# A change to a kernel

A Trainium2 kernel in raw Bass. Each change is traced through the code before it is run; then its result is given, and at the end why.

## The inputs

The reference program's inputs, by name, type and shape:

~~~text
x: float32 [16, 128, 128]
ctx_1024: float32 [16, 128, 128]
fside_Bx16xSxS2_0: float32 [16, 16, 128, 128]
L0_xattn_Wq: float32 [128, 128]
L0_xattn_bq: float32 [128]
L0_xattn_Wk: float32 [128, 128]
L0_xattn_bk: float32 [128]
L0_xattn_Wv: float32 [128, 128]
L0_xattn_bv: float32 [128]
L0_xattn_Wo: float32 [128, 128]
L0_xattn_bo: float32 [128]
L0_ffn_ln1_g: float32 [128]
L0_ffn_ln1_b: float32 [128]
L0_ffn_ln2_g: float32 [128]
L0_ffn_ln2_b: float32 [128]
L0_ffn_wq: float32 [128, 128]
L0_ffn_bq: float32 [128]
L0_ffn_wk: float32 [128, 128]
L0_ffn_bk: float32 [128]
L0_ffn_wv: float32 [128, 128]
L0_ffn_bv: float32 [128]
L0_ffn_wo: float32 [128, 128]
L0_ffn_bo: float32 [128]
L0_ffn_gate_w: float32 [128, 8]
L0_ffn_gate_b: float32 [8]
L0_ffn_w1: float32 [8, 128, 512]
L0_ffn_b1: float32 [8, 512]
L0_ffn_w2: float32 [8, 512, 128]
L0_ffn_b2: float32 [8, 128]
~~~

## The kernel

This version passes the check below. Parts that the changes do not touch are left out, as marked.

~~~python
import numpy as np
from contextlib import ExitStack
import concourse.bass as bass
from concourse import mybir
B, S, D = 16, 128, 128
NH, HD = 16, 8
E, F = 8, 512
FC = F // 128
EPS = 1e-5
SCALE = HD ** -0.5
G = 4
NG = NH // G
PAIR = 2 * S
NPAIR = B // 2
UNROLL = 4
NT = 3
ROWS = NT * NT * HD
KROWS = 96
VC = 32
# ... lines 20 to 25 stand in the diff
    if not isinstance(value, int) or value > 0:
        eng.wait_ge(sem, value)
        if apart is not None and not isinstance(value, int):
            eng.sem_inc(apart, 1)
class Step:
    def __init__(self, eng, layer, t):
        fixed = isinstance(t, int)
        snap = (lambda v: v) if fixed else eng.snap
        self.layer, self.t = layer, t
# ... lines 35 to 39 left out
    def group(self, k, g):
        return self.groups + (B * NG * self.layer + k * NG + g)
    def maxuse(self, k, g):
        return self.maxes + (B * PERM_M * (self.layer - 1) + k * PERM_M + g)
    def pair(self, j):
        return self.t * 2 + (NPAIR * self.layer + j)
# ... lines 46 to 52 stand in the diff
        def sb(name, shape, dt=f32):
            return ctx.enter_context(nc.sbuf_tensor(name, shape, dt))
        def sem(name):
            return ctx.enter_context(nc.semaphore(name))
        x_sb = sb("x_sb", [128, B, D])
        y_sb = sb("y_sb", [128, B, D])
        xn = sb("xn", [128, 2, 2, D])
# ... lines 60 to 63 left out
        ctx_in = sb("ctx_in", [128, 2, 2, D])
        hT = sb("hT", [128, 2, 2, PAIR])
        qk = sb("qk", [128, 2, PAIR])
        rest = sb("rest", [128, 2, PAIR])
        parts = sb("parts", [128, 2, NT, 2, PAIR], bf16)
# ... lines 69 to 74 stand in the diff
        maxT = sb("maxT", [128, 2, 128], bf16)
        outT = sb("outT", [128, 2, NG * S])
        rowsum_inv = sb("rowsum_inv", [128, NH])
        att = sb("att", [128, D])
        attT = sb("attT", [128, S])
# ... lines 80 to 89 left out
        cols = sb("cols", [128, 8])
        xbq_scaled = sb("xbq_scaled", [128, 1])
        rows = sb("rows", [128, 4, D])
        gate_w = sb("gate_w", [128, E])
# ... lines 94 to 102 stand in the diff
        is_best = sb("is_best", [128, B, E])
        expert_no = sb("expert_no", [128, E])
# ... lines 105 to 111 stand in the diff
        mbk = [ctx.enter_context(nc.psum_tensor(f"max_bank{i}", [128, G * S], f32)) for i in range(2)]
# ... lines 113 to 118 stand in the diff
        s_x = sem("x_loaded")
        s_w = sem("weights_loaded")
        s_moe = sem("expert_weights_loaded")
# ... lines 122 to 125 left out
        s_out = sem("out_stored")
        s_pool_const = sem("pool_constants")
# ... lines 128 to 133 left out
        s_xn = sem("xn_ready")
        s_t = sem("transposed")
        s_hT = sem("hT_ready")
        s_qkp = sem("qk_products")
        s_qk = sem("qk_ready")
        s_hi = sem("high_parts")
        s_r1 = sem("first_rest")
        s_mid = sem("middle_parts")
        s_lo = sem("low_parts")
        s_resbias = sem("residual_biased")
        s_vp = sem("v_products")
# ... lines 145 to 148 left out
        s_mparts = sem("max_parts")
        s_e = sem("scores_ready")
# ... lines 151 to 157 left out
        s_atr = sem("attention_transposed")
        s_attT = sem("attT_ready")
        s_oproj = sem("out_projected")
# ... lines 161 to 174 stand in the diff
                st = Step(eng, layer, t)
                for k in range(UNROLL):
                    slot(st, k, last)
# ... lines 178 to 183 stand in the diff
            sp.dma_start(x_sb[:, 0:4, :], xr[:, 0:4, :]).then_inc(s_x, 16)
            sp.dma_start(x_sb[:, 4:B, :], xr[:, 4:B, :]).then_inc(s_x, 16)
            for k in wx:
                sp.dma_start(wx[k][:], a["w_" + k]).then_inc(s_w, 16)
            sp.dma_start(wxo[:].rearrange("p d n -> p (d n)"),
                         bass.AP(tensor=a["w_xo"].tensor, offset=a["w_xo"].offset,
                                 ap=[[0, TQ], [HD * D, TR], [1, HD * D]])).then_inc(s_w, 16)
            sp.dma_start(cols[:], a["cols"]).then_inc(s_w, 16)
# ... lines 192 to 222 left out
            def load_ctx(first, i, pair_no):
                wait(sp, s_t, pair_no - 1)
                sp.dma_start(ctx_in[:, i, :, :],
                             a["ctx"][bass.ds(first, 2)].rearrange("b s d -> s b d")).then_inc(s_ctx[i], 16)
            sp.wait_ge(s_dve_const, 1)
            for layer in (SELF, CROSS, FFN):
                z = Step(sp, layer, 0)
                if layer == CROSS:
                    for n in range(3):
                        load_bias(n, z.batch(n), n, 0)
                    for j in range(2):
                        load_ctx(2 * j, j, z.pair(j))
# ... lines 235 to 242 stand in the diff
                def slot(st, k, last):
                    j = k // 2
                    if layer == CROSS and not (last and k >= 1):
                        load_bias(st.first + (k + 3), st.batch(k + 3), (k + 3) % 4, 0)
                    if k % 2 == 0:
                        if not (last and j == 1):
                            read_stack(layer, st.turn(j + 1), (j + 1) % 2, st.pair(j + 1))
                        if not last:
                            if layer == CROSS:
# ... lines 252 to 262 stand in the diff
            nc.gpsimd.memset(minus_half[:], -0.5).then_inc(s_pool_const, 1)
            nc.gpsimd.memset(causal[:], 0.0).then_inc(s_pool_const, 1)
            nc.gpsimd.memset(pick[:], 0.0).then_inc(s_pool_const, 1)
            nc.gpsimd.memset(in_block[:], 1.0).then_inc(s_pool_const, 1)
            pool.wait_ge(s_pool_const, 5)
            nc.gpsimd.affine_select(out=ident[:], in_=ident[:], compare_op=ALU.not_equal, fill=1.0, base=0,
                                    pattern=[[-1, 128]], channel_multiplier=1).then_inc(s_pool_const, 1)
            nc.gpsimd.affine_select(out=causal[:], in_=causal[:], compare_op=ALU.is_ge, fill=MASKED, base=0,
                                    pattern=[[1, S]], channel_multiplier=-1).then_inc(s_pool_const, 1)
            nc.gpsimd.affine_select(out=pick[:], in_=pick[:], compare_op=ALU.not_equal, fill=1.0, base=0,
                                    pattern=[[-1, NH], [0, S]], channel_multiplier=1).then_inc(s_pool_const, 1)
            nc.gpsimd.affine_select(out=in_block[:], in_=in_block[:], compare_op=ALU.is_ge, fill=0.0, base=0,
                                    pattern=[[-TR, TQ]], channel_multiplier=1).then_inc(s_pool_const, 1)
            pool.wait_ge(s_pool_const, 9)
            nc.gpsimd.affine_select(out=in_block[:], in_=in_block[:], compare_op=ALU.is_ge, fill=0.0, base=TR - 1,
                                    pattern=[[TR, TQ]], channel_multiplier=-1).then_inc(s_pool_const, 1)
            nc.gpsimd.affine_select(out=pick[:], in_=pick[:], compare_op=ALU.not_equal, fill=1.0, base=-NH,
# ... lines 280 to 285 stand in the diff
                nc.gpsimd.tensor_scalar(vareps[:], meanvar[:, :, 1], EPS, None, ALU.add).then_inc(s_ve, 1)
                wait(pool, s_ve, norm_no + 1)
                nc.gpsimd.tensor_tensor(rstd[:], vareps[:], minus_half[:], ALU.pow).then_inc(s_rstd, 1)
            def norm_no(st, j):
                return st.pair(j) if st.layer < FFN else (st.t * 4 + (2 * NPAIR + 2 * j))
            def start_pair(st, j):
# ... lines 292 to 294 left out
                if st.layer != SELF:
# ... lines 296 to 298 left out
                    for s in range(2):
                        r = res[:, st.first + (2 * j + s), :]
                        last = nc.gpsimd.tensor_tensor(r, r, row, ALU.add)
# ... lines 302 to 315 left out
            for layer in (SELF, CROSS, FFN):
# ... lines 317 to 323 left out
                def slot(st, k, last):
# ... lines 325 to 327 left out
                    if k % 2 == 1:
                        if layer == SELF and not (last and j == 1):
                            self_values(st, j + 1)
# ... lines 331 to 341 stand in the diff
                return nc.tensor.matmul(o, lhsT, rhs, start=start, stop=stop, **kw)
            def tr(o, src, stop=True):
                return nc.tensor.matmul(o, src, ident[:], start=True, stop=stop, is_transpose=True)
            def transposes(st, j):
                i = j % 2
                wait(pe, s_xn, st.pair(j) * 2 + 2)
                if st.layer == SELF:
                    wait(pe, s_r1, st.pair(j))
# ... lines 350 to 357 left out
            def qk_products(st, j):
                i, key_side = j % 2, 1 if st.layer == CROSS else 0
                wq, wk = ("xq", "xk") if st.layer == CROSS else ("fq", "fk")
                wait(pe, s_hT, st.pair(j) + 1 - NPAIR)
                mm(pb[:, 0:PAIR], wx[wq][:], hT[:, i, 0, :])
                mm(pb[:, PAIR:2 * PAIR], wx[wk][:], hT[:, i, key_side, :]).then_inc(s_qkp, 1)
            def v_products(st, j):
                i, key_side = j % 2, 1 if st.layer == CROSS else 0
                wv = wx["xv" if st.layer == CROSS else "fv"]
                for s in range(2):
                    last = mm(pb[:, s * S:(s + 1) * S], hT[:, i, key_side, s * S:(s + 1) * S], wv[:])
                last.then_inc(s_vp, 1)
            def score_maxes(st, k, g):
                wait(pe, s_mfree, st.maxuse(k, g) + (1 - 2 + MFREE_CREDIT))
                if g == 0:
                    wait(pe, s_stack[k // 2 % 2], st.turn(k // 2) * READS + READS)
                i, s, bank = k // 2 % 2, k % 2, mbk[(k * PERM_M + g) % 2]
                for h in range(G):
                    last = mm(bank[:, h * S:(h + 1) * S],
                              stack[:, i, 0, g * G + h, s * S:(s + 1) * S], stack[:, i, 1, g * G + h, s * S:(s + 1) * S])
                last.then_inc(s_mp, 1)
            def max_transposed(st, k):
                wait(pe, s_mparts, st.batch(k) + (1 - B))
                wait(pe, s_mfree, st.maxuse(k, NG) + (1 - 2 + MFREE_CREDIT))
                bank = mbk[(k * PERM_M + NG) % 2]
                nc.tensor.transpose(bank[:].bitcast(bf16)[:, 0:128], maxparts[:], identb[:]).then_inc(s_mp, 1)
# ... lines 384 to 419 left out
            def attention_transposed(st, k):
                wait(pe, s_att, st.batch(k) + 1)
                tr(fb[:, 0:S], att[:]).then_inc(s_atr, 1)
            def out_projected(st, k):
# ... lines 424 to 429 left out
                else:
                    wait(pe, s_attT, st.batch(k) + (1 - 2 * B))
# ... lines 432 to 438 stand in the diff
            for layer in (SELF, CROSS, FFN):
                z = Step(pe, layer, 0)
                full = layer != SELF
                for j in range(2):
                    if layer == CROSS and j == 0:
                        pe.wait_ge(s_r1, NPAIR)
                    if layer == FFN and j == 0:
                        pe.wait_ge(s_v, 2 * B)
# ... lines 447 to 449 left out
                    if full:
                        qk_products(z, j)
                        wait(pe, s_qk, z.pair(j) + 1 - NPAIR)
                    if full and j == 0:
                        v_products(z, 0)
                if full:
# ... lines 456 to 530 stand in the diff
                i = j % 2
                wait(act, s_t, st.pair(j) + 1)
                wait(act, s_vp, st.pair(j) - NPAIR - 1)
                if st.layer == CROSS:
                    nc.scalar.copy(hT[:, i, :, :].rearrange("p a k -> p (a k)"), pb[:]).then_inc(s_hT, 1)
                else:
                    nc.scalar.activation(hT[:, i, 0, :], pb[:, 0:PAIR], ACT.Identity,
                                         bias=cols[:, 5:6], scale=cols[:, 4:5]).then_inc(s_hT, 1)
# ... lines 539 to 558 left out
            def middle_parts(st, j):
                i, n = j % 2, 1 if st.layer == SELF else 2
                wait(act, s_r1, st.pair(j) + 1)
                nc.scalar.copy(parts[:, i, 1, 0:n, :], rest[:, 0:n, :]).then_inc(s_mid, 1)
            def exponentials(st, k, g):
                wait(act, s_e, st.group(k, g) + 1)
                wait(act, s_pv, st.group(k, g) + (1 - 4 + PV_CREDIT))
                nc.scalar.activation(probs[:, g, :], sbk[g % 2][:], ACT.Exp,
                                     scale=1.0 if st.layer == CROSS else SCALE).then_inc(s_p, 1)
            def take_out(st, k):
                wait(act, s_pv, st.group(k, NG) + PV_CREDIT)
                wait(act, s_otr, st.batch(k) + (1 - 2 + OTR_CREDIT))
                nc.scalar.copy(outT[:, k % 2, :], obk[k % 2][:]).then_inc(s_oevac, 1)
            def take_attT(st, k):
                wait(act, s_atr, st.batch(k) + (1 - 2 * B))
# ... lines 574 to 579 stand in the diff
                full = layer != SELF
                for j in range(2):
                    if full:
                        take_hT(z, j)
# ... lines 584 to 628 stand in the diff
            nc.vector.memset(vaug[:], 0.0).then_inc(s_chain, 1)
# ... lines 630 to 643 stand in the diff
            def row_stats(src, no):
                wait(dve, s_rstd, no, s_apart_dve)
                for s in range(2):
                    last = nc.vector.bn_stats(stats[:, s, :], src(s))
                last.then_inc(s_stats, 1)
                wait(dve, s_stats, no + 1, s_apart_dve)
                for s in range(2):
                    nc.vector.bn_aggr(meanvar[:, s, :], stats[:, s, :]).then_inc(s_mv, 1)
            def normalise(dst, src, no, sem_done):
                wait(dve, s_mv, no * 2 + 2)
                wait(dve, s_rstd, no + 1)
                for s in range(2):
                    nc.vector.tensor_scalar(dst(s), src(s), meanvar[:, s, 0:1], rstd[:, s:s + 1],
                                            ALU.subtract, ALU.mult).then_inc(sem_done, 1)
# ... lines 658 to 661 left out
            def xn_rows(j):
                return lambda s: xn[:, j % 2, s, :]
# ... lines 664 to 687 left out
            def take_values(st, j):
                wait(dve, s_vp, st.pair(j) + 1 - NPAIR)
                wait(dve, s_pv, (st.pair(j) * 2 - 2) * NG + PV_CREDIT)
                row = rows[:, 0 if st.layer == CROSS else 2, :]
                for s in range(2):
                    nc.vector.tensor_tensor(vaug[:, (2 * j + s) % UNROLL, :, 0:HD],
                                            pb[:, s * S:(s + 1) * S].rearrange("p (h d) -> p h d", d=HD),
                                            row.rearrange("p (h d) -> p h d", d=HD), ALU.add).then_inc(s_v, 1)
# ... lines 696 to 710 left out
            def max_parts(st, k):
                wait(dve, s_mfree, st.maxuse(k, NG) + MFREE_CREDIT)
                nc.vector.tensor_scalar(maxparts[:, 0:NH], rowmax[:], -1.0, None, ALU.mult).then_inc(s_mhi, 1)
                wait(dve, s_mhi, st.batch(k) + (1 - B))
                nc.vector.scalar_tensor_tensor(out=maxparts[:, NH:2 * NH], in0=rowmax[:], scalar=-1.0,
                                               in1=maxparts[:, 0:NH], op0=ALU.mult,
                                               op1=ALU.subtract).then_inc(s_mparts, 1)
# ... lines 718 to 750 left out
            for layer in (SELF, CROSS, FFN):
# ... lines 752 to 755 left out
                for j in range(2):
# ... lines 757 to 760 left out
                    if full and j == 0:
                        take_values(z, 0)
                if full:
                    for g in range(NG):
# ... lines 765 to 834 stand in the diff
    g = {k: np.ascontiguousarray(v) for k, v in inputs.items()}
    x_ = lambda n: g["L0_xattn_" + n]
    f_ = lambda n: g["L0_ffn_" + n]
    arrays = {
        "x": g["x"], "ctx": g["ctx_1024"], "bias": g["fside_Bx16xSxS2_0"],
        "w_xq": x_("Wq").T, "w_xk": x_("Wk").T, "w_xv": x_("Wv").T, "w_xo": x_("Wo").T,
        "w_fq": f_("wq"), "w_fk": f_("wk"), "w_fv": f_("wv"), "w_fo": f_("wo"),
        "cols": np.stack([x_("bq"), x_("bk"), f_("bq"), f_("bk"), f_("ln1_g"), f_("ln1_b"),
# ... lines 843 to 849 stand in the diff
    aps = {k: nc.dram_tensor("in_" + k, v.shape, mybir.dt.from_np(v.dtype), kind="ExternalInput").ap()
           for k, v in arrays.items()}
    out = nc.dram_tensor("out", (B, S, D), mybir.dt.float32, kind="ExternalOutput").ap()
# ... lines 853 to 855 left out
~~~

## The check

Each version is built for the chip and then run in the instruction-level simulator with its race detector on. The run must end, and the outputs must be finite and agree with the reference within bounds. A version can fail by a data race, a semaphore race, a deadlock, NaN or inf, wrong values, a read of memory that it has not written, or a refusal by the build. The simulator fills memory that was never written with NaN and refuses most reads of bytes that still belong to an earlier tile.

## Change 1, to the kernel above

~~~diff
--- before.py
+++ after.py
@@ -20,6 +20,10 @@
 MASKED = -1e30
 TR = D // HD
 TQ = S // TR
+TILE = 128
+NTILES = B * S // TILE + E - 1
+TBUF = 4
+WIDTH = 2 * D + 1
 SELF, CROSS, FFN = 0, 1, 2
 PERM_M = NG + 1
 def wait(eng, sem, value, apart=None):
@@ -46,7 +50,7 @@
     def turn(self, j):
         return self.t + (NPAIR // 2 * self.layer + j // 2)
 def build(nc, a, out):
-    f32, bf16 = mybir.dt.float32, mybir.dt.bfloat16
+    f32, bf16, i32 = mybir.dt.float32, mybir.dt.bfloat16, mybir.dt.int32
     ALU, ACT, AX = mybir.AluOpType, mybir.ActivationFunctionType, mybir.AxisListType
     ctx = ExitStack()
     with ctx:
@@ -69,6 +73,7 @@
         stack = sb("stack", [KROWS, 2, 2, NH, PAIR], bf16)
         vaug = sb("vaug", [128, UNROLL, NH, VC])
         bias_in = sb("bias_in", [128, 4, NH, S])
+        rows_out = bias_in[:].rearrange("p a h k -> p (a h k)")[:, 0:B * WIDTH].rearrange("p (b w) -> p b w", w=WIDTH)
         probs = sb("probs", [128, NG, G * S])
         rowmax = sb("rowmax", [128, NH])
         maxparts = sb("maxparts", [128, 128], bf16)
@@ -94,9 +99,8 @@
         gate_b = sb("gate_b", [128, E])
         w1 = sb("w1", [128, E, F])
         w2 = sb("w2", [128, E, FC, D])
-        b1 = sb("b1", [128, E, FC])
-        b2 = sb("b2", [1, E, D])
-        ones_row = sb("ones_row", [1, S])
+        b1_rows = sb("b1_rows", [128, E, F])
+        b2_rows = sb("b2_rows", [128, E, D])
         hn2T = sb("hn2T", [128, B * S])
         logits = sb("logits", [128, B, E])
         best = sb("best", [128, B])
@@ -105,7 +109,23 @@
         place = sb("place", [128, B, E])
         first_best = sb("first_best", [128, B])
         onehot = sb("onehot", [128, B, E])
-        mid = sb("mid", [128, 2, FC, S])
+        before = sb("before", [128, 128])
+        ones = sb("ones", [128, 128])
+        prefix = sb("prefix", [128, 2, B // 2 + B, E])
+        tile_ends = sb("tile_ends", [128, B])
+        over_end = sb("over_end", [128, E, B])
+        starts = sb("starts", [128, 2, E // 2 + E])
+        place_in = sb("place_in", [128, B, E])
+        position = sb("position", [128, B])
+        position_i = sb("position_i", [128, B], i32)
+        tile_no = sb("tile_no", [128, NTILES])
+        started = sb("started", [1, NTILES, E])
+        tile_expert = sb("tile_expert", [1, NTILES])
+        tile_expert_i = sb("tile_expert_i", [1, NTILES], i32)
+        filler = sb("filler", [128, WIDTH])
+        tile_in = vaug[:].rearrange("p b h c -> p (b h c)")[:, 0:TBUF * WIDTH].rearrange("p (b w) -> p b w", w=WIDTH)
+        hn2T_tile, moe = xn[:, 0, :, :], xn[:, 1, :, :]
+        mid, midT = probs[:, 0:2, :], probs[:, 2:4, :]
         pb = ctx.enter_context(nc.psum_tensor("prep_bank", [128, 512], f32))
         fb = ctx.enter_context(nc.psum_tensor("finish_bank", [128, 512], f32))
         sbk = [ctx.enter_context(nc.psum_tensor(f"score_bank{i}", [128, G * S], f32)) for i in range(2)]
@@ -113,6 +133,7 @@
         obk = [ctx.enter_context(nc.psum_tensor(f"out_bank{i}", [128, NG * S], f32)) for i in range(2)]
         scratch = nc.dram_tensor("parts_scratch", (2, 2, NT, HD, NH, PAIR), bf16, kind="Internal").ap()
         row_elems = NH * PAIR
+        routed = nc.dram_tensor("routed_rows", (NTILES * TILE, WIDTH), f32, kind="Internal").ap()
         WRITES, READS = 2 * NT * 16, (NT + 1) * 16
         s_apart_dve = sem("waited_apart_dve")
         s_apart_pool = sem("waited_apart_pool")
@@ -161,14 +182,27 @@
         s_res = sem("residual_done")
         s_g = sem("gate_products")
         s_hn2 = sem("hn2T_ready")
-        s_rr = sem("residuals_summed")
+        s_copied = sem("rows_copied")
+        s_rr = sem("rows_summed")
         s_chain = sem("gate_chain")
+        s_onehot = sem("choices_ready")
+        s_rank = sem("rank_products")
+        s_route = sem("positions_ready")
+        s_fill = sem("filler_written")
+        s_routed = sem("rows_routed")
+        s_tile = [sem(f"tile_loaded{i}") for i in range(TBUF)]
+        s_stored = [sem(f"tile_stored{i}") for i in range(TBUF)]
+        s_xT = sem("tile_transposed")
+        s_tT = sem("hn2T_tile_ready")
         s_up = sem("hidden_products")
-        s_mid2 = sem("hidden_ready")
+        s_mid2 = sem("hidden_biased")
+        s_midp = sem("hidden_transposed")
+        s_midT = sem("midT_ready")
         s_dn = sem("expert_output")
-        s_acc = sem("expert_added")
+        s_moe_out = sem("moe_ready")
+        s_sum = sem("tile_summed")
         P_CREDIT, PV_CREDIT, OEV_CREDIT, OTR_CREDIT, RES_CREDIT, MFREE_CREDIT = 2, 4, 2, 2, 1, 2
-        DN_CREDIT, ACC_CREDIT = 2, 2
+        SUM_CREDIT, COPY_CREDIT = 1, 1
         block = ctx.enter_context(nc.Block())
         def steps(eng, layer, slot):
             def body(t, last):
@@ -178,6 +212,15 @@
             with eng.Fori(0, B // UNROLL - 1) as t:
                 body(t, False)
             body(B // UNROLL - 1, True)
+        def tile_slots(eng, slot):
+            slot(0, 0)
+            with eng.Fori(0, (NTILES - 3) // TBUF) as t:
+                for k in range(1, TBUF + 1):
+                    slot(eng.snap(t * TBUF + k), k)
+            for s in range(NTILES - 2, NTILES + 1):
+                slot(s, s)
+        def due(s, k, ahead):
+            return 0 <= s + ahead < NTILES if isinstance(s, int) else True
         @block.sync
         def _(sp):
             xr = a["x"].rearrange("b s d -> s b d")
@@ -235,8 +278,11 @@
                 if layer == SELF:
                     sp.dma_start(w1[:], a["w1"].rearrange("e h f -> h e f")).then_inc(s_moe, 16)
                     sp.dma_start(w2[:], a["w2"].rearrange("e (c p) h -> p e c h", p=128)).then_inc(s_moe, 16)
-                    sp.dma_start(b1[:], a["b1"]).then_inc(s_moe, 16)
-                    sp.dma_start(b2[:], a["b2"]).then_inc(s_moe, 16)
+                    sp.dma_start(b1_rows[:], a["b1"].partition_broadcast(128)).then_inc(s_moe, 16)
+                    sp.dma_start(b2_rows[:], a["b2"].partition_broadcast(128)).then_inc(s_moe, 16)
+                    sp.wait_ge(s_pool_const, 18)
+                    sp.dma_start(routed.rearrange("(t p) w -> p t w", p=TILE),
+                                 filler[:].unsqueeze(1).to_broadcast([128, NTILES, WIDTH])).then_inc(s_fill, 16)
                 write_parts(layer, z.turn(0), 0, z.pair(0))
                 read_stack(layer, z.turn(0), 0, z.pair(0))
                 write_parts(layer, z.turn(1), 1, z.pair(1))
@@ -252,11 +298,17 @@
                                 load_ctx(st.first + 2 * (j + 2), j, st.pair(j + 2))
                             write_parts(layer, st.turn(j + 2), j, st.pair(j + 2))
                 steps(sp, layer, slot)
-            outr = out.rearrange("b s d -> s b d")
-            with sp.Fori(0, B // 2) as t:
-                sp.wait_ge(s_acc, t * (2 * E) + (2 * E + ACC_CREDIT))
-                sp.dma_start(outr[:, bass.ds(t * 2, 2), :], x_sb[:, bass.ds(t * 2, 2), :]).then_inc(s_out, 16)
-            sp.wait_ge(s_out, 16 * (B // 2))
+            sp.wait_ge(s_routed, 16 * B)
+            def load_tile(i, buf):
+                wait(sp, s_stored[buf], (i - buf) * (16 // TBUF))
+                sp.dma_start(tile_in[:, buf, :], routed[bass.ds(i * TILE, TILE), :]).then_inc(s_tile[buf], 16)
+            for i in range(TBUF - 1):
+                load_tile(i, i)
+            with sp.Fori(0, (NTILES - TBUF + 1) // TBUF) as t:
+                for k in range(TBUF):
+                    load_tile(sp.snap(t * TBUF + (TBUF - 1 + k)), (TBUF - 1 + k) % TBUF)
+            for i in range(TBUF):
+                sp.wait_ge(s_stored[i], 16 * ((NTILES - 1 - i) // TBUF + 1))
         @block.gpsimd
         def _(pool):
             nc.gpsimd.memset(ident[:], 0.0).then_inc(s_pool_const, 1)
@@ -280,6 +332,17 @@
                                     pattern=[[-1, NH], [0, S]], channel_multiplier=1).then_inc(s_pool_const, 1)
             nc.gpsimd.iota(expert_no[:], pattern=[[1, E]], base=0, channel_multiplier=0,
                            allow_small_or_imprecise_dtypes=True).then_inc(s_pool_const, 1)
+            nc.gpsimd.memset(before[:], 1.0).then_inc(s_pool_const, 1)
+            nc.gpsimd.memset(filler[:], 0.0).then_inc(s_pool_const, 1)
+            nc.gpsimd.iota(tile_ends[:], pattern=[[TILE, B]], base=0, channel_multiplier=0,
+                           allow_small_or_imprecise_dtypes=True).then_inc(s_pool_const, 1)
+            nc.gpsimd.iota(tile_no[:], pattern=[[1, NTILES]], base=0, channel_multiplier=0,
+                           allow_small_or_imprecise_dtypes=True).then_inc(s_pool_const, 1)
+            pool.wait_ge(s_pool_const, 16)
+            nc.gpsimd.affine_select(out=before[:], in_=before[:], compare_op=ALU.is_gt, fill=0.0, base=0,
+                                    pattern=[[1, 128]], channel_multiplier=-1).then_inc(s_pool_const, 1)
+            nc.gpsimd.iota(filler[:].bitcast(i32)[:, 2 * D:WIDTH], pattern=[[0, 1]], base=B * S,
+                           channel_multiplier=1).then_inc(s_pool_const, 1)
             pool.wait_ge(s_w, 16 * 15)
             def inverse_deviation(norm_no):
                 wait(pool, s_mv, norm_no * 2 + 2, s_apart_pool)
@@ -331,11 +394,33 @@
                         if not last:
                             low_parts(st, j + 2)
                 steps(pool, layer, slot)
+            pool.wait_ge(s_e, 2 * B * NG)
+            nc.gpsimd.iota(rows_out.bitcast(i32)[:, :, 2 * D], pattern=[[S, B]], base=0,
+                           channel_multiplier=1).then_inc(s_rr, 1)
             with pool.Fori(0, NPAIR) as t:
                 inverse_deviation(t + 4 * NPAIR)
-                pool.wait_ge(s_hn2, t + 1)
-                last = nc.gpsimd.tensor_tensor(x_sb[:, bass.ds(t * 2, 2), :], x_sb[:, bass.ds(t * 2, 2), :],
-                                               y_sb[:, bass.ds(t * 2, 2), :], ALU.add).then_inc(s_rr, 1)
+                nc.gpsimd.tensor_tensor(rows_out[:, bass.ds(t * 2, 2), D:2 * D], x_sb[:, bass.ds(t * 2, 2), :],
+                                        y_sb[:, bass.ds(t * 2, 2), :], ALU.add).then_inc(s_rr, 1)
+            pool.wait_ge(s_fill, 16)
+            pool.wait_ge(s_rr, NPAIR + 1)
+            pool.wait_ge(s_copied, NPAIR + COPY_CREDIT)
+            pool.wait_ge(s_route, 1)
+            for n in range(B):
+                nc.gpsimd.indirect_dma_start(
+                    out=routed, out_offset=bass.IndirectOffsetOnAxis(ap=position_i[:, n:n + 1], axis=0),
+                    in_=rows_out[:, n, :], in_offset=None).then_inc(s_routed, 16)
+            def store_tile(i, buf):
+                wait(pool, s_sum, i + (1 + SUM_CREDIT), s_apart_pool)
+                nc.gpsimd.indirect_dma_start(
+                    out=out.rearrange("b s d -> (b s) d"),
+                    out_offset=bass.IndirectOffsetOnAxis(ap=tile_in[:, buf, :].bitcast(i32)[:, 2 * D:WIDTH], axis=0),
+                    in_=tile_in[:, buf, D:2 * D], in_offset=None,
+                    bounds_check=B * S - 1, oob_is_err=False).then_inc(s_stored[buf], 16)
+            with pool.Fori(0, NTILES // TBUF) as t:
+                for k in range(TBUF):
+                    store_tile(t * TBUF + k, k)
+            for i in range(NTILES // TBUF * TBUF, NTILES):
+                store_tile(i, i % TBUF)
         @block.tensor
         def _(pe):
             def mm(o, lhsT, rhs, start=True, stop=True, **kw):
@@ -432,7 +517,6 @@
                     mm(fb[:, 0:D], attT[:], wx["fo"][:]).then_inc(s_oproj, 1)
             pe.sem_inc(s_pv, PV_CREDIT)
             pe.sem_inc(s_otr, OTR_CREDIT)
-            pe.sem_inc(s_dn, DN_CREDIT)
             pe.wait_ge(s_pool_const, 12)
             pe.wait_ge(s_dve_const, 4)
             pe.wait_ge(s_w, 16 * 15)
@@ -456,75 +540,101 @@
                     for g in range(NG):
                         score_maxes(z, 0, g)
                     max_transposed(z, 0)
-                for g in range(NG // 2):
-                    scores(z, 0, g)
-                    if full:
-                        score_maxes(z, 1, g)
                 def slot(st, k, last):
                     j = k // 2
-                    more = not (last and k >= UNROLL - 1)
-                    more2 = not (last and k >= UNROLL - 2)
+                    more = not (last and k == UNROLL - 1)
                     next_pair = k % 2 == 1 and not (last and j == 1)
                     pair_after = k % 2 == 0 and not last
-                    for g in range(NG // 2, NG):
-                        add_outputs(st, k, g - 2)
-                        scores(st, k, g)
-                        if full and more:
-                            score_maxes(st, k + 1, g)
+                    scores(st, k, 0)
+                    if full and more:
+                        score_maxes(st, k + 1, 0)
+                    scores(st, k, 1)
+                    if full and more:
+                        score_maxes(st, k + 1, 1)
+                    add_outputs(st, k, 0)
+                    scores(st, k, 2)
+                    if full and more:
+                        score_maxes(st, k + 1, 2)
+                    add_outputs(st, k, 1)
+                    if full and next_pair:
+                        wait(pe, s_qk, st.pair(j + (1 if last else 2)) + (1 - NPAIR))
+                        v_products(st, j + 1)
+                    scores(st, k, 3)
+                    if full and more:
+                        score_maxes(st, k + 1, 3)
                     add_outputs(st, k, 2)
                     if pair_after:
                         if full:
                             wait(pe, s_v, st.batch(2 * (j + 1)))
                         transposes(st, j + 2)
-                    if more:
-                        if full:
-                            max_transposed(st, k + 1)
-                        scores(st, k + 1, 0)
                     add_outputs(st, k, 3)
-                    if full and more2:
-                        score_maxes(st, k + 2, 0)
-                    if more:
-                        scores(st, k + 1, 1)
+                    if full and more:
+                        max_transposed(st, k + 1)
                     out_transposed(st, k)
-                    if full and more2:
-                        score_maxes(st, k + 2, 1)
-                    if full and pair_after:
-                        qk_products(st, j + 2)
-                    if full and next_pair:
-                        wait(pe, s_qk, st.pair(j + (1 if last else 2)) + (1 - NPAIR))
-                        v_products(st, j + 1)
-                    if layer == FFN:
-                        attention_transposed(st, k)
                     if full:
+                        if layer == FFN:
+                            attention_transposed(st, k)
+                        if pair_after:
+                            qk_products(st, j + 2)
                         out_projected(st, k)
                 steps(pe, layer, slot)
             pe.wait_ge(s_v, 3 * B)
             pe.wait_ge(s_res, 3 * B + RES_CREDIT)
-            with pe.Fori(0, NPAIR) as t:
-                pe.wait_ge(s_xn, t * 2 + (3 * B + 2))
-                for s in range(2):
-                    last = tr(pb[:, s * S:(s + 1) * S], xn[:, 0, s, :])
-                last.then_inc(s_t, 1)
-                pe.wait_ge(s_hn2, t + 1)
+            with pe.Fori(0, NPAIR // 2) as t:
+                for i in range(2):
+                    pe.wait_ge(s_xn, t * 4 + (3 * B + 2 + 2 * i))
+                    pe.wait_ge(s_hn2, t * 2 + i)
+                    for s in range(2):
+                        last = tr(pb[:, s * S:(s + 1) * S], xn[:, i, s, :])
+                    last.then_inc(s_t, 1)
+            pe.wait_ge(s_hn2, NPAIR)
             for n in range(B):
                 last = mm(fb[:, n * E:(n + 1) * E], hn2T[:, n * S:(n + 1) * S], gate_w[:])
             last.then_inc(s_g, 1)
+            pe.wait_ge(s_onehot, 1)
+            mm(fb[:, 0:B * E], before[:], onehot[:].rearrange("p b e -> p (b e)"))
+            mm(fb[:, B * E:2 * B * E], ones[:], onehot[:].rearrange("p b e -> p (b e)")).then_inc(s_rank, 1)
+            def expert(i):
+                return pe.value_load(tile_expert_i[0:1, i:i + 1] if isinstance(i, int)
+                                     else tile_expert_i[0:1, bass.ds(i, 1)], min_val=0, max_val=E - 1)
+            def tile_transposed(i, k):
+                wait(pe, s_tile[k % TBUF], (i - k % TBUF) * (16 // TBUF) + 16)
+                wait(pe, s_tT, i - 1)
+                tr(pb[:, k % 2 * S:(k % 2 + 1) * S], tile_in[:, k % TBUF, 0:D]).then_inc(s_xT, 1)
+            def hidden(i, k):
+                e = expert(i)
+                wait(pe, s_tT, i + 1)
+                wait(pe, s_mid2, i - 1)
+                mm(sbk[k % 2][:], hn2T_tile[:, k % 2, :], w1[:, bass.ds(e, 1), :].rearrange("p o f -> p (o f)")).then_inc(s_up, 1)
+            def hidden_transposed(i, k):
+                wait(pe, s_mid2, i + 1)
+                wait(pe, s_midT, i - 1)
+                for c in range(FC):
+                    last = tr(mbk[k % 2][:, c * S:(c + 1) * S], mid[:, k % 2, c * 128:(c + 1) * 128])
+                last.then_inc(s_midp, 1)
+            def expert_output(i, k):
+                e = expert(i)
+                wait(pe, s_midT, i + 1)
+                wait(pe, s_moe_out, i + (SUM_CREDIT - 1))
+                for c in range(FC):
+                    last = mm(obk[k % 2][:, 0:D], midT[:, k % 2, c * S:(c + 1) * S],
+                              w2[:, bass.ds(e, 1), c, :].rearrange("p o d -> p (o d)"), start=c == 0, stop=c == FC - 1)
+                last.then_inc(s_dn, 1)
             pe.wait_ge(s_moe, 64)
-            with pe.Fori(0, B) as n:
-                hn = hn2T[:, bass.ds(n * S, S)]
-                def hidden(e):
-                    for c in range(FC):
-                        last = mm(sbk[e % 2][:, c * S:(c + 1) * S], w1[:, e, c * 128:(c + 1) * 128], hn)
-                    last.then_inc(s_up, 1)
-                hidden(0)
-                for e in range(E):
-                    if e + 1 < E:
-                        hidden(e + 1)
-                    pe.wait_ge(s_mid2, n * E + (e + 1))
-                    pe.wait_ge(s_acc, n * E + (e + 1 - 2 + ACC_CREDIT))
-                    for c in range(FC):
-                        mm(obk[e % 2][:, 0:D], mid[:, e % 2, c, :], w2[:, e, c, :], start=c == 0, stop=False)
-                    mm(obk[e % 2][:, 0:D], ones_row[:], b2[:, e, :], start=False).then_inc(s_dn, 1)
+            pe.wait_ge(s_route, 1)
+            tile_transposed(0, 0)
+            tile_transposed(1, 1)
+            hidden(0, 0)
+            def expert_slot(s, k):
+                if due(s, k, 1):
+                    hidden(s + 1, k + 1)
+                if due(s, k, 0):
+                    hidden_transposed(s, k)
+                if due(s, k, 2):
+                    tile_transposed(s + 2, k + 2)
+                if due(s, k, -1):
+                    expert_output(s - 1, k - 1)
+            tile_slots(pe, expert_slot)
         @block.scalar
         def _(act):
             def take_hT(st, j):
@@ -574,6 +684,7 @@
                 nc.scalar.copy(attT[:], fb[:, 0:S]).then_inc(s_attT, 1)
             act.sem_inc(s_p, P_CREDIT)
             act.sem_inc(s_oevac, OEV_CREDIT)
+            act.sem_inc(s_copied, COPY_CREDIT)
             act.wait_ge(s_dve_const, 5)
             for layer in (SELF, CROSS, FFN):
                 z = Step(act, layer, 0)
@@ -584,45 +695,53 @@
                         take_qk(z, j)
                     high_parts(z, j, z.turn(j) * WRITES)
                     middle_parts(z, j)
-                for g in range(NG // 2):
-                    exponentials(z, 0, g)
                 def slot(st, k, last):
                     j = k // 2
-                    more = not (last and k >= UNROLL - 1)
                     pair_after = k % 2 == 0 and not last
-                    parts_due = k % 2 == 1 and not last
+                    exponentials(st, k, 0)
+                    exponentials(st, k, 1)
+                    if k % 2 == 1 and not last:
+                        middle_parts(st, j + 2)
                     exponentials(st, k, 2)
-                    if parts_due and full:
-                        take_qk(st, j + 2)
                     exponentials(st, k, 3)
                     if pair_after and full:
                         take_hT(st, j + 2)
-                    if parts_due and full:
-                        high_parts(st, j + 2, st.turn(j + 2) * WRITES)
                     if pair_after and not full:
                         high_parts(st, j + 2, st.turn(j + 2) * WRITES)
-                    if more:
-                        exponentials(st, k + 1, 0)
                     take_out(st, k)
-                    if more:
-                        exponentials(st, k + 1, 1)
-                    if parts_due:
-                        middle_parts(st, j + 2)
                     if layer == FFN:
                         take_attT(st, k)
+                    if full:
+                        if pair_after:
+                            take_qk(st, j + 2)
+                            high_parts(st, j + 2, st.turn(j + 2) * WRITES)
                 steps(act, layer, slot)
-            with act.Fori(0, NPAIR) as t:
-                act.wait_ge(s_t, t + (3 * NPAIR + 1))
-                nc.scalar.activation(hn2T[:, bass.ds(t * PAIR, PAIR)], pb[:, 0:PAIR], ACT.Identity,
-                                     bias=cols[:, 7:8], scale=cols[:, 6:7]).then_inc(s_hn2, 1)
-            with act.Fori(0, B) as n:
-                for e in range(E):
-                    act.wait_ge(s_up, n * E + (e + 1))
-                    act.wait_ge(s_dn, n * E + (e + 1 - 2 + DN_CREDIT))
-                    for c in range(FC):
-                        last = nc.scalar.activation(mid[:, e % 2, c, :], sbk[e % 2][:, c * S:(c + 1) * S], ACT.Relu,
-                                                    bias=b1[:, e, c:c + 1], scale=1.0)
-                    last.then_inc(s_mid2, 1)
+            act.wait_ge(s_e, 2 * B * NG)
+            with act.Fori(0, NPAIR // 2) as t:
+                for i in range(2):
+                    n = act.snap(t * 2 + i)
+                    act.wait_ge(s_xn, n * 2 + (3 * B + 2))
+                    nc.scalar.copy(rows_out[:, bass.ds(n * 2, 2), 0:D], xn[:, i, :, :]).then_inc(s_copied, 1)
+                    act.wait_ge(s_t, n + (3 * NPAIR + 1))
+                    nc.scalar.activation(hn2T[:, bass.ds(n * PAIR, PAIR)], pb[:, 0:PAIR], ACT.Identity,
+                                         bias=cols[:, 7:8], scale=cols[:, 6:7]).then_inc(s_hn2, 1)
+            def take_tile(i, k):
+                act.wait_ge(s_xT, i + 1)
+                wait(act, s_up, i - 1)
+                nc.scalar.activation(hn2T_tile[:, k % 2, :], pb[:, k % 2 * S:(k % 2 + 1) * S], ACT.Identity,
+                                     bias=cols[:, 7:8], scale=cols[:, 6:7]).then_inc(s_tT, 1)
+            def rectify(i, k):
+                act.wait_ge(s_midp, i + 1)
+                wait(act, s_dn, i - 1)
+                nc.scalar.activation(midT[:, k % 2, :], mbk[k % 2][:], ACT.Relu).then_inc(s_midT, 1)
+            take_tile(0, 0)
+            take_tile(1, 1)
+            def expert_slot(s, k):
+                if due(s, k, 0):
+                    rectify(s, k)
+                if due(s, k, 2):
+                    take_tile(s + 2, k + 2)
+            tile_slots(act, expert_slot)
         @block.vector
         def _(dve):
             nc.vector.memset(stack[64:KROWS, :, :, :, :], 0.0).then_inc(s_dve_const, 1)
@@ -630,14 +749,17 @@
             dve.wait_ge(s_chain, 1)
             nc.vector.memset(vaug[:, :, :, HD:HD + 1], 1.0).then_inc(s_dve_const, 1)
             nc.vector.memset(maxparts[:], 0.0).then_inc(s_dve_const, 1)
-            nc.vector.memset(ones_row[:], 1.0).then_inc(s_chain, 1)
+            nc.vector.memset(ones[:], 1.0).then_inc(s_chain, 1)
+            nc.vector.memset(prefix[:], 0.0).then_inc(s_chain, 1)
+            nc.vector.memset(starts[:], 0.0).then_inc(s_chain, 1)
             dve.wait_ge(s_pool_const, 6)
             nc.vector.tensor_copy(identb[:], ident[:]).then_inc(s_dve_const, 1)
             dve.wait_ge(s_w, 16 * 15)
             nc.vector.tensor_scalar(xbq_scaled[:], cols[:, 0:1], SCALE, None, ALU.mult).then_inc(s_dve_const, 1)
             dve.sem_inc(s_res, RES_CREDIT)
             dve.sem_inc(s_mfree, MFREE_CREDIT)
-            dve.sem_inc(s_acc, ACC_CREDIT)
+            dve.sem_inc(s_moe_out, SUM_CREDIT)
+            dve.sem_inc(s_sum, SUM_CREDIT)
             dve.wait_ge(s_x, 32)
             def norm_no(st, j):
                 return st.pair(j) if st.layer < FFN else (st.t * 4 + (2 * NPAIR + 2 * j))
@@ -765,70 +887,122 @@
                         row_maxes(z, 0, g)
                     max_parts(z, 0)
                     take_maxT(z, 0)
-                    for g in range(NG // 2):
-                        row_maxes(z, 1, g)
                 def slot(st, k, last):
                     j = k // 2
-                    more = not (last and k >= UNROLL - 1)
-                    more2 = not (last and k >= UNROLL - 2)
+                    more = not (last and k == UNROLL - 1)
                     next_pair = k % 2 == 1 and not (last and j == 1)
                     pair_after = k % 2 == 0 and not last
                     rest_due = k % 2 == 1 and not last
+                    if full and more:
+                        row_maxes(st, k + 1, 0)
+                    if rest_due:
+                        first_rest(st, j + 2)
                     if pair_after:
                         norm_stats(st, j + 2)
                     if full and more:
-                        row_maxes(st, k + 1, 2)
+                        row_maxes(st, k + 1, 1)
                     if pair_after:
                         norm_between(st, j + 2)
                     if full and more:
-                        row_maxes(st, k + 1, 3)
-                        max_parts(st, k + 1)
+                        row_maxes(st, k + 1, 2)
+                    if full and next_pair:
+                        take_values(st, j + 1)
                     if pair_after:
                         norm_rows(st, j + 2)
                     if full and more:
+                        row_maxes(st, k + 1, 3)
+                        max_parts(st, k + 1)
                         take_maxT(st, k + 1)
-                    if rest_due:
-                        first_rest(st, j + 2)
-                    if full and more2:
-                        row_maxes(st, k + 2, 0)
                     attention(st, k)
-                    if full and more2:
-                        row_maxes(st, k + 2, 1)
-                    if full and next_pair:
-                        take_values(st, j + 1)
                     if full:
                         residual(st, k)
                 steps(dve, layer, slot)
             dve.wait_ge(s_res, 3 * B + RES_CREDIT)
-            with dve.Fori(0, NPAIR) as t:
-                rows_of = lambda s: y_sb[:, t * 2 + s, :]
-                row_stats(rows_of, t + 4 * NPAIR)
-                dve.wait_ge(s_t, t + 3 * NPAIR)
-                normalise(lambda s: xn[:, 0, s, :], rows_of, t + 4 * NPAIR, s_xn)
-            chain = [2]
+            with dve.Fori(0, NPAIR // 2) as t:
+                for i in range(2):
+                    n = dve.snap(t * 2 + i)
+                    rows_of = lambda s: y_sb[:, n * 2 + s, :]
+                    row_stats(rows_of, n + 4 * NPAIR)
+                    dve.wait_ge(s_t, n + (3 * NPAIR - 1))
+                    dve.wait_ge(s_copied, n + (COPY_CREDIT - 1))
+                    normalise(xn_rows(i), rows_of, n + 4 * NPAIR, s_xn)
+            chain = [4]
             def link(ins):
                 chain[0] += 1
                 ins.then_inc(s_chain, 1)
                 dve.wait_ge(s_chain, chain[0])
+            over_b = lambda t: t.unsqueeze(1).to_broadcast([128, B, E])
+            over_e = lambda t: t.unsqueeze(2).to_broadcast([128, B, E])
             dve.wait_ge(s_g, 1)
-            over_b = lambda t: t[:].unsqueeze(1).to_broadcast([128, B, E])
-            over_e = lambda t: t[:].unsqueeze(2).to_broadcast([128, B, E])
             link(nc.vector.tensor_tensor(logits[:], fb[:, 0:B * E].rearrange("p (b e) -> p b e", e=E),
-                                         over_b(gate_b), ALU.add))
+                                         over_b(gate_b[:]), ALU.add))
             link(nc.vector.tensor_reduce(best[:], logits[:], AX.X, ALU.max))
-            link(nc.vector.tensor_tensor(is_best[:], logits[:], over_e(best), ALU.is_equal))
-            link(nc.vector.tensor_scalar(is_best[:], is_best[:], -float(E), float(E), ALU.mult, ALU.add))
-            link(nc.vector.tensor_tensor(place[:], is_best[:], over_b(expert_no), ALU.add))
+            link(nc.vector.tensor_tensor(is_best[:], logits[:], over_e(best[:]), ALU.is_equal))
+            link(nc.vector.scalar_tensor_tensor(out=place[:], in0=is_best[:], scalar=-float(E), in1=over_b(expert_no[:]),
+                                                op0=ALU.mult, op1=ALU.add))
             link(nc.vector.tensor_reduce(first_best[:], place[:], AX.X, ALU.min))
-            link(nc.vector.tensor_tensor(onehot[:], over_b(expert_no), over_e(first_best), ALU.is_equal))
-            dve.wait_ge(s_rr, NPAIR)
-            with dve.Fori(0, B) as n:
-                r = x_sb[:, n, :]
-                for e in range(E):
-                    dve.wait_ge(s_dn, n * E + (e + 1 + DN_CREDIT))
-                    dve.wait_ge(s_acc, n * E + (e + ACC_CREDIT))
-                    nc.vector.scalar_tensor_tensor(out=r, in0=obk[e % 2][:, 0:D], scalar=onehot[:, n, e:e + 1],
-                                                   in1=r, op0=ALU.mult, op1=ALU.add).then_inc(s_acc, 1)
+            nc.vector.scalar_tensor_tensor(
+                out=onehot[:], in0=over_e(first_best[:]), scalar=float(E), in1=over_b(expert_no[:]),
+                op0=ALU.add, op1=ALU.is_equal).then_inc(s_onehot, 1)
+            dve.wait_ge(s_rank, 1)
+            half_b, half_e = B // 2, E // 2
+            link(nc.vector.tensor_copy(prefix[:, 0, half_b:, :],
+                                       fb[:, B * E:2 * B * E].rearrange("p (b e) -> p b e", e=E)))
+            i, step = 0, 1
+            while step < B:
+                link(nc.vector.tensor_tensor(prefix[:, 1 - i, half_b:, :], prefix[:, i, half_b:, :],
+                                             prefix[:, i, half_b - step:half_b - step + B, :], ALU.add))
+                i, step = 1 - i, step * 2
+            link(nc.vector.tensor_tensor(over_end[:], prefix[:, i, half_b + B - 1, :].unsqueeze(2).to_broadcast([128, E, B]),
+                                         tile_ends[:].unsqueeze(1).to_broadcast([128, E, B]), ALU.is_gt))
+            link(nc.vector.tensor_reduce(starts[:, 0, half_e:], over_end[:], AX.X, ALU.add))
+            j, step = 0, 1
+            while step < E:
+                link(nc.vector.tensor_tensor(starts[:, 1 - j, half_e:], starts[:, j, half_e:],
+                                             starts[:, j, half_e - step:half_e - step + E], ALU.add))
+                j, step = 1 - j, step * 2
+            start = starts[:, j, half_e - 1:half_e - 1 + E]
+            link(nc.vector.tensor_tensor(place_in[:], fb[:, 0:B * E].rearrange("p (b e) -> p b e", e=E),
+                                         prefix[:, i, half_b - 1:half_b - 1 + B, :], ALU.add))
+            link(nc.vector.scalar_tensor_tensor(out=place[:], in0=over_b(start), scalar=float(TILE), in1=place_in[:],
+                                                op0=ALU.mult, op1=ALU.add))
+            link(nc.vector.tensor_tensor(place_in[:], place[:], onehot[:], ALU.mult))
+            link(nc.vector.tensor_reduce(position[:], place_in[:], AX.X, ALU.add))
+            link(nc.vector.tensor_copy(position_i[:], position[:]))
+            link(nc.vector.tensor_tensor(started[:], tile_no[0:1, :].unsqueeze(2).to_broadcast([1, NTILES, E]),
+                                         starts[0:1, j, half_e - 1:half_e - 1 + E].unsqueeze(1).to_broadcast([1, NTILES, E]),
+                                         ALU.is_ge))
+            link(nc.vector.tensor_reduce(tile_expert[:], started[:], AX.X, ALU.add))
+            nc.vector.tensor_scalar(tile_expert_i[:], tile_expert[:], -1.0, None, ALU.add).then_inc(s_route, 1)
+            dve.wait_ge(s_route, 1)
+            dve.wait_ge(s_moe, 64)
+            def expert(i):
+                return dve.value_load(tile_expert_i[0:1, i:i + 1] if isinstance(i, int)
+                                      else tile_expert_i[0:1, bass.ds(i, 1)], min_val=0, max_val=E - 1)
+            def hidden_biased(i, k):
+                e = expert(i)
+                dve.wait_ge(s_up, i + 1)
+                wait(dve, s_midp, i - 1)
+                nc.vector.tensor_tensor(mid[:, k % 2, :], sbk[k % 2][:],
+                                        b1_rows[:, bass.ds(e, 1), :].rearrange("p o f -> p (o f)"),
+                                        ALU.add).then_inc(s_mid2, 1)
+            def tile_summed(i, k):
+                e = expert(i)
+                dve.wait_ge(s_dn, i + 1)
+                wait(dve, s_sum, i + (SUM_CREDIT - 1))
+                nc.vector.tensor_tensor(moe[:, k % 2, :], obk[k % 2][:, 0:D],
+                                        b2_rows[:, bass.ds(e, 1), :].rearrange("p o d -> p (o d)"),
+                                        ALU.add).then_inc(s_moe_out, 1)
+                dve.wait_ge(s_moe_out, i + (1 + SUM_CREDIT))
+                r = tile_in[:, k % TBUF, D:2 * D]
+                nc.vector.tensor_tensor(r, r, moe[:, k % 2, :], ALU.add).then_inc(s_sum, 1)
+            hidden_biased(0, 0)
+            def expert_slot(s, k):
+                if due(s, k, 1):
+                    hidden_biased(s + 1, k + 1)
+                if due(s, k, -1):
+                    tile_summed(s - 1, k - 1)
+            tile_slots(dve, expert_slot)
 def kernel(**inputs):
     import concourse.bacc as bacc
     from concourse.bass_utils import run_bass_kernel_spmd
@@ -843,7 +1017,7 @@
                           f_("ln2_g"), f_("ln2_b")], axis=1),
         "xbv": x_("bv"), "xbo": x_("bo"), "fbv": f_("bv"), "fbo": f_("bo"),
         "gate_w": f_("gate_w"), "gate_b": f_("gate_b"), "w1": f_("w1"), "w2": f_("w2"),
-        "b1": f_("b1").reshape(E, FC, 128).transpose(2, 0, 1), "b2": f_("b2").reshape(1, E, D),
+        "b1": f_("b1"), "b2": f_("b2"),
     }
     arrays = {k: np.ascontiguousarray(v) for k, v in arrays.items()}
     nc = bacc.Bacc("TRN2", target_bir_lowering=False, num_devices=1)
~~~

### Trace

1. Hunks in order.
- Constants: `NTILES` = 16 + 7 = 23, `TBUF` = 4, `WIDTH` = 257; `i32` added.
- `rows_out` aliases `bias_in` (4112 of 8192 columns).
- `b1_rows` [128,8,512] and `b2_rows` [128,8,128] replace `b1`, `b2`, `ones_row`.
- Routing buffers added; `tile_in` aliases `vaug` (1028 of 2048); `hn2T_tile`, `moe` alias `xn`; `mid`, `midT` alias `probs`.
- DRAM `routed` [2944,257]; new semaphores and credits; `tile_slots`, `due`.
- SP: broadcast loads, fill of `routed`, `load_tile`, final waits on `s_stored`.
- Pool: new constants (`s_pool_const` to 18), row ids, residual sums, scatter, `store_tile`.
- PE, ACT, DVE: attention slots reordered, LN2 loop uses both `xn` slots, rank matmuls into `fb`, expert tiles through `pb`, `sbk`, `mbk`, `obk`.
- Host: `b1`, `b2` passed unreshaped.

2. Space. Growth per partition: 16 KiB + 4 KiB for the bias rows, about 6 KiB of routing buffers, less 4 KiB (`b2`) and 4 KiB (`mid`): about 17 KiB net. Several allocations are left out, so the total cannot be formed.

3. Constants. The passing count is 12, matching `pe.wait_ge(s_pool_const, 12)`. Four more give 16; `pool.wait_ge(s_pool_const, 16)` precedes the `affine_select` on `before` and the iota into `filler`; SP waits for 18. PE reads `before` after `s_onehot`, which follows `s_rstd` increments issued on Pool after those constants. `chain = [4]` counts the `vaug` memset plus three new ones.

4. `rows_out` over `bias_in`. Pool and ACT both wait `s_e >= 2*B*NG` = 128, the end of the CROSS scores; `load_bias` is printed only under `layer == CROSS`. The reader of `bias_in` is left out. The Pool sum reads `y_sb` after `inverse_deviation` waits on `s_mv`, which DVE raises after `s_res >= 49`. The dropped `pool.wait_ge(s_hn2, t + 1)` stood before an in-place write of `x_sb` that is gone. The scatter waits `s_fill` 16, `s_rr` 9 (iota + 8), `s_copied` 9 (credit + 8), `s_route` 1. All 257 columns are written before it.

5. LN2 loop. DVE n=0 waits `s_t >= 23`, n=2 waits `s_t >= 25` and `s_copied >= 2`, so the transpose and copy of pair 0 finish before `xn[:, 0]` is rewritten. PE n waits `s_xn >= 50 + 2n` and `s_hn2 >= n`, which frees `pb[:, 0:PAIR]`. ACT n waits `s_t >= n + 25`. For n=7: `s_xn` 64, `s_hn2` 7, `s_t` 32, all reachable.

6. Routing. `rows` of `fb`: the gate logits are read before `s_onehot`, then columns 0:128 and 128:256 are rewritten with `start=True`. DVE reads them after `s_rank`. `place` = expert − 8·is_best; the minimum plus 8 gives the first best expert. The scans with steps 1, 2, 4, 8 read offsets 7, 6, 4, 0, inside the zeroed padding of 8; steps 1, 2, 4 fit the padding of 4. Tiles per expert are ceil(count/128), at most 16 + 7 = 23 in total. `tile_expert` − 1 lies in 0..7; an empty expert shares its start with the next, which wins. Filler ids 2048+p are dropped by `bounds_check=B * S - 1`. `position_i` is linked before the `s_route` instruction.

7. Tile DMA counts. SP loads 0..2, then 5 trips of 4 give 3..22. Tile 7 (buf 3) waits `s_stored[3] >= 16`, tile 22 (buf 2) waits 80. Final waits: 96, 96, 96, 80, matching six, six, six and five stores. `tile_slots` runs s = 0, 1..20, 21..23; parity and buffer follow since `t * TBUF` is a multiple of 4. `vaug` is free: loads follow `s_routed`, hence `s_route`, hence the end of attention. Store i waits `s_sum >= i + 2`, raised by the last DVE write.

8. Deadlock in the expert stage? PE slot s runs `hidden(s+1)`, `hidden_transposed(s)`, `tile_transposed(s+2)`, `expert_output(s-1)`. Load s+2 needs store s−2, which needs `expert_output(s-2)`, issued in slot s−1. ACT `rectify(s)` needs `s_dn >= s-1`, also slot s−1. No cycle appears.

9. `pb` bank. `pb` is [128,512] f32, 2 KiB per partition: one bank. Tile i uses columns 0:128 or 128:256 of it, on all 128 partitions. Writer: `tile_transposed` with `wait(pe, s_tile...)` and `wait(pe, s_tT, i - 1)`. Reader: `take_tile` with `act.wait_ge(s_xT, i + 1)`. Does anything keep transpose i apart from the ACT read of tile i−1?
- Prologue: `tile_transposed(0, 0)` raises `s_xT` to 1, releasing `take_tile(0, 0)`, which reads `pb[:, 0:128]`. `tile_transposed(1, 1)` follows with `wait(pe, s_tT, 0)`; the value is an int and not above 0, so `wait` emits nothing. It waits only for `s_tile[1] >= 16` and writes `pb[:, 128:256]`. Nothing orders that write with the ACT read.
- Slot 0: `hidden(1)` waits `s_tT >= 2`, so both reads finish before `tile_transposed(2)`. In slot s, `hidden(s+1)` waits `s_tT >= s+2`, covering take s+1 before transpose s+2; slot 20 covers tile 22 likewise. The steady state is closed.
- The Trainium skill, "PSUM — Partial Sum Buffer", states that a TensorE write and a ScalarE read in one bank and quadrant collide even at disjoint columns, and that guarding goes by bank, not address. The prologue pair is such a conflict, on every run.

10. Other expert banks. `sbk`, `mbk`, `obk` alternate between two tensors. `hidden(i)` waits `s_mid2 >= i-1`, `hidden_transposed(i)` waits `s_midT >= i-1`, `expert_output(i)` waits `s_moe_out >= i` with credit 1: each frees tile i−2's bank. `mid` waits `s_midp >= i-1`, `midT` waits `s_dn >= i-1`, `moe` waits `s_sum >= i`. The `hn2T_tile` write follows `s_route`, after all `s_copied`-side reads only through `s_routed`, which waits `s_copied` 9. DVE reads one PSUM input per instruction; Pool touches no PSUM.

11. Reordered attention slots. The prologue scores, exponentials and early row maxes go; their waits move with the functions into the slot. `maxuse` order stays g 0..3 then `max_transposed`. In `pb`: even slot has `transposes` after `s_v`, then `qk_products` after `s_hT`; odd slot has `v_products` after `s_qk`. `take_qk` and `high_parts` now sit in the even slot, before `first_rest` and `middle_parts` in the odd one. `attT` read and `out_projected` keep their order in `fb`. The bodies of `scores`, `add_outputs`, `row_maxes` and `take_qk` are left out.

12. Weighing. Counts, aliases and routing values close on the printed lines, and no wait cycle was found. The one open fault is step 9: `tile_transposed(1, 1)` writes the `pb` bank with no wait on `s_tT` while `take_tile(0, 0)` may read it. It is met at the start of the expert stage, unless space refuses the build first, which cannot be summed. The forecast is a PSUM bank conflict reported as a data race; a pass needs the unordered same-bank pair to go unreported.

Verdict before the run: it fails with a data race (chance of passing: 30 in 100).

### Result

The version failed with a data race.

~~~text
PsumBankConflict: PSUM bank conflict (core 0): Activation READ(prep_bank) and the earlier PE WRITE(prep_bank) both use PSUM bank 0, partitions 0-31, and nothing orders them: the earlier instruction is PE instruction #3620 and engine Activation is only synchronized with PE instructions through #3619.
Prior Instruction I-3790 :  PE Matmult wait:S[tile_loaded1]>=16 out=[dt.float32@prep_bank_set+128:[[512, 128], [1, 128]]] in=[dt.float32@ident_set:[[128, 128], [1, 128]], dt.float32@vaug_set+257:[[2048, 128], [1, 128]]] start_tensor_calc=True stop_tensor_calc=True is_transpose=True tile_size=(128, 128) tile_position=(0, 0)  update:S[tile_transposed]++1
Current Instruction I-5061 : ACT Activation wait:S[tile_transposed]>=1 out=[dt.float32@xn_set:[[512, 128], [1, 128]]] in=[dt.float32@prep_bank_set:[[512, 128], [1, 128]], dt.float32@cols_set+7:[[8, 128], [1, 1]], dt.float32@cols_set+6:[[8, 128], [1, 1]], 0] func=ActivationFunctionType.Identity  update:S[hn2T_tile_ready]++1
~~~

## Trying a fix

Step 9 found this: PE #3620, I-3790, is `tile_transposed(1, 1)`, waiting only for `tile_loaded1`; ACT I-5061, `take_tile(0, 0)`, is synchronized through #3619. The repair tried makes every transpose into `pb` await all earlier takes: `s_tT` at least `i`, prologue included.

~~~diff
--- before.py
+++ after.py
@@ -600,5 +600,5 @@
             def tile_transposed(i, k):
                 wait(pe, s_tile[k % TBUF], (i - k % TBUF) * (16 // TBUF) + 16)
-                wait(pe, s_tT, i - 1)
+                wait(pe, s_tT, i)
                 tr(pb[:, k % 2 * S:(k % 2 + 1) * S], tile_in[:, k % TBUF, 0:D]).then_inc(s_xT, 1)
             def hidden(i, k):
~~~

Transpose 1 now waits for `s_tT` 1, which `take_tile(0, 0)` raises after reading the bank; that take needs only `s_xT` 1, so no cycle arises. Later transposes ask for a count that `hidden(s + 1)` already awaits. No space or increment changes. The remaining risk is a fault in the expert stage that the stop hid, such as a register-indexed operand or an indirect store; the printed counts speak against one. Chance of passing: 82 in 100.

The patched version passed the check.

The run confirms that holding transpose 1 behind `take_tile(0, 0)` is enough for the check; the patched version was not run on a chip. It cures the fault and gives up one overlap: transpose 1 beside the first take. Since only tile 1 lacked the order, a `pe.wait_ge(s_tT, 1)` between the two prologue calls would do too.

## Why change 1 failed

The deciding rule comes from the Trainium skill, "PSUM — Partial Sum Buffer": a TensorE write and a ScalarE read in one bank and quadrant collide even at disjoint columns. Before the change, `pe.wait_ge(s_hn2, t + 1)` at the end of each LN2 trip kept PE off `pb` until ACT had read it, and no expert tile passed through that bank.

A chip would be harmed when the two accesses overlap in time: the same page reports a collision error and mostly wrong read data (not run on a chip).

The trace in hindsight. The forecast was right. Step 9 decided it, naming the exact pair and the wait that the prologue drops. The space doubt of steps 2 and 12 is settled: the build accepted the kernel. Step 4 (the reader of `bias_in`) and step 11 (bodies of `scores`, `add_outputs`, `row_maxes`, `take_qk`) rested on left-out lines; the patched version keeps them unchanged and passed, so the simulator found no fault there. Step 10's "only through `s_routed`" is false, though its conclusion holds: the activations that raise `s_hn2` stand behind the copies that raise `s_copied`, PE waits for `s_hn2` at `NPAIR` before the tile transposes, and `take_tile` waits for their `s_xT`. The trace named no second fault, and none showed.

To carry over. When two halves of a PSUM double buffer are column ranges of one 2 KiB tensor, check each engine's access to one half against any other engine's access to the other half, since ordering is needed per bank and 32-partition quadrant, whatever the columns. Check the prologue trips first, where a wait value of 0 emits no wait.
